# A change to a kernel

A Trainium2 kernel in raw Bass. Each change is traced through the code before it is run; then its result is given, and at the end why.

## The inputs

The reference program's inputs, by name, type and shape:

~~~text
x: float32 [4, 256, 128]
ctx_1024: float32 [4, 1601, 128]
L0_xattn_Wq: float32 [128, 128]
L0_xattn_bq: float32 [128]
L0_xattn_Wk: float32 [128, 128]
L0_xattn_bk: float32 [128]
L0_xattn_Wv: float32 [128, 128]
L0_xattn_bv: float32 [128]
L0_xattn_Wo: float32 [128, 128]
L0_xattn_bo: float32 [128]
L0_ffn_Wr: float32 [8, 128]
L0_ffn_W1: float32 [8, 128, 512]
L0_ffn_b1: float32 [8, 512]
L0_ffn_Wo: float32 [512, 128]
L0_ffn_bo: float32 [128]
L0_ffn_gamma: float32 [128]
L0_ffn_beta: float32 [128]
~~~

## The kernel

This version passes the check below. Parts that the changes do not touch are left out, as marked.

~~~python
from contextlib import ExitStack
import numpy as np
import concourse.bass as bass
from concourse import mybir
F32 = mybir.dt.float32
BF16 = mybir.dt.bfloat16
I32 = mybir.dt.int32
ALU = mybir.AluOpType
ACT = mybir.ActivationFunctionType
AX = mybir.AxisListType
P = 128
B, L, D = 4, 256, 128
NK = 1601
H, DH = 16, 8
TOPK = NK // 2
NI, NE = 512, 8
KC = 13
KR = NK - (KC - 1) * P
QT = L // P
G = 2 * QT
NG = B * H * QT // G
NT = B * H * QT
RING = 3
HR = 8
VD = DH + 1
CUT = 1024
PART = DH * 3
NSEG = 8
SEG = NK // NSEG
NV = 24
AIM = 8
LEAN = 0.2
SHIFT = 1.0
SLOPE = 1.0 / (2 * NK * 0.4)
STIFF0, STIFF1 = 400.0, 600.0
AIMED = float(NK - 2 * (TOPK - AIM))
XC = 4
XN = 4
BISECT = 48
BIG = 1e30
LOST = 1024.0
MOST = P * (int(LOST) + 1)
QSCALE = float(1.0 / np.sqrt(DH))
def build(nc, x, ctx, ctxT, WqT, bq, WkT, bk, WvT, bv, WoT, bo, WrT, W1, b1, Wf, bf, gamma, beta,
          ident_in, blocks_in, heads_in, ranks_in, firsts_in, picks_in, out):
    with ExitStack() as es:
        def sb(name, shape, dt=F32):
            return es.enter_context(nc.sbuf_tensor(name, shape, dt))
        def sem(name):
            return es.enter_context(nc.semaphore(name))
        k_parts = nc.dram_tensor("k_parts", [B * H * PART, NK], BF16).ap()
        q_parts = [nc.dram_tensor(f"q_parts{g}", [B * H * PART, L], BF16).ap() for g in range(3)]
        tops = nc.dram_tensor("tops", [NG, P, G * 2], BF16).ap()
        SN, PN = RING * G * NK, KC * L
        arena = sb("arena", [P, SN + 2 * PN])
        S = arena[:, 0:SN]
        PT = [arena[:, SN + i * PN:SN + (i + 1) * PN].rearrange("p (c q) -> p c q", c=KC) for i in range(2)]
        y = [sb(f"y{i}", [P, NK]) for i in range(2)]
        drop = [sb(f"drop{i}", [P, NK], BF16) for i in range(G)]
        signs = sb("signs", [P, G, NK], mybir.dt.int8)
        kst_flat = sb("kst", [P, HR * NK], BF16)
        kst = kst_flat[:].rearrange("p (a k) -> p a k", a=HR)
        qst = sb("qst", [P, HR, L], BF16)
        V_all = sb("V_all", [P, KC, B * H * VD])
        heads_q = sb("heads_q", [P, NG * G * VD])
        cand = sb("cand", [P, G, NSEG * 8])
        top = sb("top", [P, G, NV])
        hit = sb("hit", [P, G, NV - 1])
        pick = sb("pick", [P, 2 * G, NV - 1])
        sums = sb("sums", [P, 2 * G])
        thr4, nxt = sums[:, 0:G], sums[:, G:2 * G]
        found = sb("found", [P, G])
        c_one4 = sb("c_one4", [P, G])
        rank = sb("rank", [P, G])
        seg8 = sb("seg8", [P, G])
        bad = sb("bad", [P, G])
        bad2 = sb("bad2", [P, G])
        badf = sb("badf", [1, 1])
        badi = sb("badi", [1, G + 1], I32)
        mx = sb("mx", [P, G, 2])
        shift = sb("shift", [P, NT])
        unit = sb("unit", [P, NT])
        nunit = sb("nunit", [P, NT])
        base = sb("base", [P, NT])
        trial = sb("trial", [P, NT])
        thr = sb("thr", [P, NT])
        nmax = sb("nmax", [P, NT])
        sgn = [sb(f"sgn{i}", [P, NT]) for i in range(2)]
        c_neg = sb("c_neg", [P, G])
        f_off, w_off, i_off = (sb(n, [P, G]) for n in ("f_off", "w_off", "i_off"))
        slope, goal = sb("slope", [P, G]), sb("goal", [P, G])
        f_at = sb("f_at", [P, G])
        f_lo, f_hi, f_u, gain = (sb(n, [P, QT]) for n in ("f_lo", "f_hi", "f_u", "gain"))
        top_w = sb("top_w", [P, G])
        top_hl = sb("top_hl", [P, G, 2], BF16)
        lo, hi, mid, cnt, keep, w0, w1, w2 = (sb(n, [P, 1]) for n in ("lo", "hi", "mid", "cnt", "keep", "w0", "w1", "w2"))
        ident = sb("ident", [P, P])
        ident_b = sb("ident_b", [P, P], BF16)
        heads1 = sb("heads1", [P, H])
        ranks = sb("ranks", [P, NV - 1])
        firsts = sb("firsts", [P, NE])
        ones = sb("ones", [P, 1])
        wo = sb("wo", [P, D])
        wr = sb("wr", [P, NE])
        bqc, bkc = sb("bqc", [P, 1]), sb("bkc", [P, 1])
        bob, bfb, gab, beb = (sb(n, [P, D]) for n in ("bob", "bfb", "gab", "beb"))
        eps5, eps12 = sb("eps5", [P, 1]), sb("eps12", [P, 1])
        ps = es.enter_context(nc.psum_tensor("ps", [P, 8, 512], F32))
        psf = ps[:].rearrange("p a b -> p (a b)")
        used = [0]
        def carve(n, dt=F32):
            a = arena[:, used[0]:used[0] + n]
            used[0] += n
            if dt == BF16:
                a = a.bitcast(BF16)
            return a
# ... lines 117 to 143 left out
        T = QT * P
        def carve_from(slot):
            used[0] = slot * G * NK
        def each(n, m=B):
            return [carve(n) for _ in range(m)]
        def tiles(arr):
            return [a.rearrange("p (t d) -> p t d", t=QT) for a in arr]
# ... lines 151 to 167 left out
        assert used[0] <= 2 * G * NK
        assert NE + (NE + 2) // 3 < KC and NI == 4 * P and B == 4 and 3 * P <= (B - 1) * H * VD
        def w1_at(e, c):
            return (V_all[:, e, c * P:c * P + P] if c < 3 else
                    V_all[:, NE + e // 3, e % 3 * P:e % 3 * P + P])
        kfree = kst_flat[:].bitcast(F32)
# ... lines 174 to 214 left out
        s_stk = sem("s_stk")
        s_sc = sem("s_sc")
        s_ev = sem("s_ev")
        s_nm = sem("s_nm")
        s_cnt = [sem(f"s_cnt{i}") for i in range(4)]
        s_thr = [sem(f"s_thr{i}") for i in range(4)]
# ... lines 221 to 231 left out
        s_av = sem("s_av")
# ... lines 233 to 262 left out
        NW = 6
        NCONST = 11
        ps_heads = ps[:, 3, P:P + G * VD]
        ps_bad = ps[0:1, 7, 0:G]
        def ps_x(x):
            return psf[:, (4 + x % 2 * 2) * 512:(6 + x % 2 * 2) * 512]
        CHAIN = [0, 1, 2, 6]
        UP = [0, 0, 4, 0]
        def ps_chain(b):
            return ps[:, CHAIN[b], 0:T]
        def ps_up(b, c):
            return ps[:, UP[b] + c // 2, c % 2 * T:c % 2 * T + T]
        ps_down = ps[:, 7, 0:T]
        ps_mask = ps[:, 2, 0:T]
        def S_at(g, k, a=0, n=NK):
            at = (g % RING * G + k) * NK + a
            return S[:, at:at + n]
        def S_dyn(g, k):
            return S[:, bass.ds(k * NK + g % RING * G * NK, NK)]
        def col(t, n=1):
            return slice(t, t + n)
        def col_dyn(g, k):
            return bass.ds(k + g * G, 1)
        def stages(s):
            return [0 <= s - i < NG for i in range(5)] + [s + 1 < NG]
        block = es.enter_context(nc.Block())
        @block.sync
        def _(sp):
            def column(vec):
                return vec.rearrange("(p a) -> p a", a=1)
            full = (KC - 1) * P
            def stacked(n):
                if n >= HR:
                    sp.wait_ge(s_x, XN * (n - HR + 1))
                if n >= 1:
                    sp.wait_ge(s_stk, 96 * n)
                rows = slice(n * PART, (n + 1) * PART)
                for g in range(3):
                    at = slice(PART * g, PART * (g + 1))
                    sp.dma_start(kst[at, n % HR, :], k_parts[rows, :]).then_inc(s_stk, 16)
                    sp.dma_start(qst[at, n % HR, :], q_parts[g][rows, :]).then_inc(s_stk, 16)
            def highest(g):
                sp.wait_ge(s_tw, g + 1)
                sp.dma_start(tops[g], top_hl[:].rearrange("p k c -> p (k c)")).then_inc(s_tst, 16)
                sp.wait_ge(s_tst, 16 * (g + 1))
                if g >= 1:
                    sp.wait_ge(s_tld, 64 * g)
                for a in range(2):
                    for c in range(2):
                        sp.dma_start(qst[3 * PART + c:3 * PART + c + 1, (g * 2 + a) % HR, :].rearrange("o (t p) -> o t p", p=P),
                                     tops[g].rearrange("p (o k c) -> c o k p", o=1, c=2)[c, :, a * QT:(a + 1) * QT, :],
                                     allow_slow_non_contiguous=True).then_inc(s_tld, 16)
            def inputs(b):
                if b >= 2:
                    sp.wait_ge(s_m, b - 1)
                    sp.wait_ge(s_pxn, b - 1)
                i = b % 2
                sp.dma_start(cT[i], ctxT[b * D:b * D + D, :]).then_inc(s_pin[i], 16)
                sp.dma_start(xin[i], x[b * L:b * L + L, :].rearrange("(t p) d -> p t d", p=P)).then_inc(s_pin[i], 16)
                sp.dma_start(cx[i][:, 0:KC - 1, 0:D],
                             ctx[b * NK:b * NK + full, :].rearrange("(c p) d -> p c d", p=P)).then_inc(s_pin[i], 16)
                sp.dma_start(cx[i][0:KR, KC - 1, 0:D], ctx[b * NK + full:(b + 1) * NK, :]).then_inc(s_pin[i], 16)
# ... lines 325 to 358 left out
            def epilogue_loads(s):
                if s == NG - 1:
                    sp.wait_ge(s_av, NT // B * (B - 1))
                    sp.dma_start(V_all[:, 0:NE, 0:3 * P], W1[:, :, 0:3 * P].rearrange("e d n -> d e n")).then_inc(s_ew, 16)
                    for e in range(0, NE, 3):
# ... lines 364 to 392 left out
        def _(pool):
# ... lines 394 to 404 left out
            def highest(g):
                c = col(g * G, G)
                pool.wait_ge(s_nm, g + 1)
                if g >= 1:
                    pool.wait_ge(s_tst, 16 * g)
                pool.tensor_tensor(top_w[:], nmax[:, c], shift[:, c], ALU.add)
                pool.drain()
                pool.tensor_copy(top_hl[:, :, 0], top_w[:])
                pool.drain()
                pool.tensor_tensor(top_hl[:, :, 1], top_w[:], top_hl[:, :, 0], ALU.subtract).then_inc(s_tw, 1)
            def weigh(f, stiff):
                pool.tensor_tensor(i_off[:], f, f, ALU.mult)
                pool.drain()
                pool.tensor_scalar(i_off[:], i_off[:], stiff, None, ALU.add)
                pool.drain()
                pool.tensor_tensor(i_off[:], i_off[:], c_neg[:], ALU.pow)
                pool.drain()
                pool.tensor_tensor(w_off[:], f, i_off[:], ALU.mult)
                pool.drain()
            def first_step(g, h):
                pool.wait_ge(s_cnt[0], G * g + (h + 1) * QT)
                for j in range(QT):
                    t = g * G + h * QT + j
                    pool.tensor_scalar(trial[:, col(t)], sgn[0][:, col(t)], nunit[:, col(t)], base[:, col(t)],
                                       ALU.mult, ALU.add).then_inc(s_thr[1], 1)
            def after_first(g):
                pool.tensor_scalar(f_off[:], sgn[0][:, col(g * G, G)], -1.0, AIMED, ALU.mult, ALU.add)
                pool.drain()
                weigh(f_off[:], STIFF0)
            def gains(f, h):
                for j in range(QT):
                    k = h * QT + j
                    pool.tensor_scalar(gain[:, col(j)], f[:, col(k)], w_off[:, col(k)], 1.0, ALU.mult, ALU.add)
            def second_step(g, h):
                pool.wait_ge(s_cnt[1], G * g + (h + 1) * QT)
                c, k = col(g * G + h * QT, QT), col(h * QT, QT)
                pool.tensor_scalar(f_at[:, k], sgn[1][:, c], -1.0, AIMED, ALU.mult, ALU.add)
                pool.drain()
                gains(f_at, h)
                pool.tensor_tensor(f_u[:], f_at[:, k], unit[:, c], ALU.mult)
                pool.drain()
                pool.tensor_scalar(gain[:], gain[:], 0.4, 2.2, ALU.max, ALU.min)
                pool.drain()
                for j in range(QT):
                    t = g * G + h * QT + j
                    pool.tensor_scalar(trial[:, col(t)], f_u[:, col(j)], gain[:, col(j)], trial[:, col(t)],
                                       ALU.mult, ALU.add).then_inc(s_thr[2], 1)
                pool.tensor_tensor(slope[:, k], gain[:], unit[:, c], ALU.mult)
                pool.drain()
            def after_second(g):
                pool.tensor_tensor(goal[:], trial[:, col(g * G, G)], unit[:, col(g * G, G)], ALU.add)
                weigh(f_at[:], STIFF1)
            def third_step(g, h):
                pool.wait_ge(s_cnt[2], G * g + (h + 1) * QT)
                c, k = col(g * G + h * QT, QT), col(h * QT, QT)
                pool.tensor_scalar(f_off[:, k], sgn[0][:, c], -1.0, AIMED, ALU.mult, ALU.add)
                pool.tensor_scalar(f_lo[:], sgn[0][:, c], LEAN - 1, AIMED * (1 - LEAN), ALU.mult, ALU.add)
# ... lines 462 to 464 left out
                for j in range(QT):
                    pool.tensor_scalar(f_u[:, col(j)], f_lo[:, col(j)], f_hi[:, col(j)], slope[:, col(h * QT + j)],
                                       ALU.max, ALU.mult)
                pool.drain()
                pool.tensor_scalar(gain[:], gain[:], 0.4, 2.2, ALU.max, ALU.min)
                pool.drain()
                for j in range(QT):
                    t = g * G + h * QT + j
                    pool.tensor_scalar(trial[:, col(t)], f_u[:, col(j)], gain[:, col(j)], goal[:, col(h * QT + j)],
                                       ALU.mult, ALU.add).then_inc(s_thr[3], 1)
            def settle(g):
                n = NV - 1
                pool.wait_ge(s_top, g + 1)
                pool.tensor_tensor(hit[:], ranks[:].unsqueeze(1).broadcast_to([P, G, n]),
                                   rank[:].unsqueeze(2).broadcast_to([P, G, n]), ALU.subtract)
                pool.tensor_tensor(bad2[:], top[:, :, 1], trial[:, col(g * G, G)], ALU.subtract)
                pool.drain()
                pool.tensor_scalar(hit[:], hit[:], 0.0, None, ALU.is_equal)
                pool.tensor_scalar(bad2[:], bad2[:], 0.0, None, ALU.is_lt)
                pool.drain()
                pool.tensor_tensor(pick[:, 0:G, :], hit[:], top[:, :, 0:n], ALU.mult)
                pool.tensor_tensor(pick[:, G:2 * G, :], hit[:], top[:, :, 1:n + 1], ALU.mult)
                pool.drain()
                while n > 3:
                    m = (n + 1) // 2
                    pool.tensor_tensor(pick[:, :, 0:n - m], pick[:, :, 0:n - m], pick[:, :, m:n], ALU.add)
# ... lines 491 to 496 left out
                pool.tensor_tensor(bad[:], seg8[:], thr4, ALU.subtract)
                pool.tensor_scalar(found[:], thr4, 0.0, None, ALU.is_gt)
                pool.tensor_tensor(thr[:, col(g * G, G)], thr4, c_one4[:], ALU.mult)
                pool.tensor_tensor(nxt, nxt, thr4, ALU.subtract)
                pool.drain()
                pool.tensor_scalar(bad[:], bad[:], 0.0, None, ALU.is_lt)
                pool.tensor_scalar(nxt, nxt, 0.0, None, ALU.is_equal)
                pool.drain()
                pool.tensor_tensor(bad[:], bad[:], bad2[:], ALU.mult)
# ... lines 506 to 512 left out
            for s in range(NG + 4):
# ... lines 514 to 533 left out
                if s == NG:
                    pool.wait_ge(s_epk, 16)
                    pool.tensor_copy(picks_b, picks).then_inc(s_epb, 1)
            pool.wait_ge(s_msk, NT)
            for h in range(B):
                pool.wait_ge(s_xn, h + 1)
                for dst, src, vec in ((xnb, xn2, bfb), (x1b, x1, beb)):
                    pool.tensor_tensor(dst[h].rearrange("p (n d) -> p n d", n=QT),
                                       src[h].rearrange("p (n d) -> p n d", n=QT),
                                       vec[:].unsqueeze(1).broadcast_to([P, QT, D]), ALU.add).then_inc(s_ads, 1)
        @block.scalar
        def _(act):
            act.wait_ge(s_cset1, 1)
            act.wait_ge(s_w, 16 * NW)
            for b in range(B + 1):
                if b < B:
                    act.wait_ge(s_pst, b + 1)
                    act.activation(rstd, agg[:, :, 1], ACT.Sqrt, bias=eps5[:]).then_inc(s_psd, 1)
                if b > 0:
                    act.wait_ge(s_kr, b)
                    act.activation(kp[(b - 1) % 2][1], kres, ACT.Copy).then_inc(s_k1, 1)
                if b < B:
                    act.wait_ge(s_k, b + 1)
                    if b >= 2:
                        act.wait_ge(s_pout[b % 2], 12 * 16)
                        act.wait_ge(s_kr, b - 1)
                    act.activation(kf[b % 2], psf[:, 0:NK], ACT.Identity, bias=bkc[:])
                    act.activation(kp[b % 2][0], psf[:, 0:NK], ACT.Identity, bias=bkc[:]).then_inc(s_kc, 1)
                if b > 0:
                    act.wait_ge(s_vmc, b)
                    act.activation(sig, var, ACT.Sqrt).then_inc(s_sg, 1)
                if b < B:
                    act.wait_ge(s_pxt, b + 1)
                    act.activation(xnT, ps[:, 6, 0:L], ACT.Copy).then_inc(s_pxc, 1)
            act.wait_ge(s_st0, B)
            def count(g, r, k):
                t = g * G + k
                if r == 0:
                    if k == 0 and g >= 1:
                        act.wait_ge(s_cnt[3], G * g)
                    act.wait_ge(s_ev, 2 * t + 2)
                else:
                    act.wait_ge(s_thr[r], t + 1)
                act.activation(signs[:, k, :], S_at(g, k), ACT.Sign, bias=trial[:, col(t)], scale=-1.0,
                               accum_out=sgn[r % 2][:, col(t)]).then_inc(s_cnt[r], 1)
            def weights(g, i):
                x = g * 2 * XN + i
                h, j = i // XN, i % XN
                if j == 0 and g >= 1:
                    act.wait_ge(s_av, (g - 1) * G + (h + 1) * QT)
                act.wait_ge(s_x, x + 1)
                n, m = (XC, P) if j < XN - 1 else (KC - XC * j, KR)
                act.activation(PT[h][0:m, XC * j:XC * j + n, :],
                               ps_x(x)[0:m, 0:n * L].rearrange("p (c q) -> p c q", c=n), ACT.Exp).then_inc(s_exp, 1)
            def heads_back(h):
                act.wait_ge(s_hb, h + 1)
                act.activation(ecnT[h], ps_chain(h), ACT.Copy).then_inc(s_hc, 1)
            def deviation(h):
                act.wait_ge(s_st1, h + 1)
                act.activation(estd[h], eag[h][:, :, 1], ACT.Sqrt, bias=eps5[:]).then_inc(s_sd1, 1)
            def normed_T(h):
                act.wait_ge(s_xt, h + 1)
                act.activation(xnT2[h], ps_chain(h), ACT.Copy).then_inc(s_xc, 1)
            def choice_T(h):
                act.wait_ge(s_ot, h + 1)
                act.activation(oneT_b[h], ps_chain(h)[0:NE, :], ACT.Copy)
                act.activation(oneT[h], ps_chain(h)[0:NE, :], ACT.Copy).then_inc(s_oc, 1)
            def gelu(h):
                act.wait_ge(s_xu, NE * (h + 1))
                for c in range(NI // P):
                    act.activation(hT[h][:, c, :], ps_up(h, c), ACT.Gelu).then_inc(s_gl, 1)
            def last_deviation(h):
                act.wait_ge(s_st2, h + 1)
                act.activation(estd[h], eag[h][:, :, 1], ACT.Sqrt, bias=eps12[:]).then_inc(s_sd2, 1)
            def early_parts(s, k):
                for b in range(B - 1):
                    if (s, k) == (NG, 1):
                        heads_back(b)
                    if (s, k) == (NG, 2):
                        deviation(b)
                    if (s, k) == (NG, 3):
                        normed_T(b)
                    if (s, k) == (NG + 1, 0):
                        choice_T(b)
                if (s, k) == (NG + 3, 0):
                    gelu(0)
            for s in range(NG + 4):
# ... lines 621 to 624 left out
                for i in range(2 * XN):
                    if on[3]:
                        weights(s - 3, i)
                    if on[1] and i < 6:
                        count(s - 1, 1 + i // 2, i % 2 * 2)
                        count(s - 1, 1 + i // 2, i % 2 * 2 + 1)
                    if s >= NG and i % 2 == 1:
                        early_parts(s, i // 2)
            heads_back(3)
# ... lines 634 to 641 left out
        def _(pe):
            pe.wait_ge(s_w, 16 * NW)
            def values(b, first, last, done):
                if first == 0:
                    pe.wait_ge(s_pin[b % 2], 64 * (b // 2 + 1))
                    if b > 0:
                        pe.wait_ge(s_vbc, b)
                else:
                    pe.wait_ge(s_vac, b + 1)
                for c in range(first, last):
                    m = P if c < KC - 1 else KR
                    mm = pe.matmul(ps[0:m, 4 + (c - first) // 4, (c - first) % 4 * D:(c - first) % 4 * D + D],
                                   cT[b % 2][:, c * P:c * P + m], wv, start=True, stop=True)
                mm.then_inc(done, 1)
            def keys(b, first):
                if b > 0:
                    pe.wait_ge(s_kc, b)
                for c in range(first, first + 2):
                    n = min(512, NK - 512 * c)
                    mm = pe.matmul(ps[:, c, 0:n], wk, cT[b % 2][:, 512 * c:512 * c + n], start=True, stop=True)
                if first == 2:
                    mm.then_inc(s_k, 1)
            def moments_by_k(b):
                pe.wait_ge(s_mc, b + 1)
                pe.matmul(ps[:, 7, 0:D], gram[:, 0:D], wk, start=True, stop=True)
                pe.matmul(ps[0:1, 7, D:2 * D], gram[:, D:D + 1], wk, start=True, stop=True)
                pe.matmul(ps[:, 7, 2 * D:2 * D + 1], wk, gram[:, D:D + 1], start=True, stop=True).then_inc(s_mk2, 1)
            def covariance(b):
                pe.wait_ge(s_mk2c, b + 1)
                pe.matmul(ps[:, 7, 0:D], wk, t1, start=True, stop=False)
                pe.matmul(ps[:, 7, 0:D], krow[0:1, :], nkrow[0:1, :], start=False, stop=True).then_inc(s_cv, 1)
            def spread(b):
                pe.wait_ge(s_cvc, b + 1)
                pe.wait_ge(s_qp, b + 1)
                pe.matmul(ps[:, 6, 0:L], cov, qf[b % 2], start=True, stop=True).then_inc(s_z, 1)
            def variance(b):
                pe.wait_ge(s_zc, b + 1)
                for t in range(QT):
                    q = slice(t * P, t * P + P)
                    pe.matmul(ps[:, 7, t * 32:t * 32 + H], zq[:, q], heads1[:], start=True, stop=True)
                    mm = pe.matmul(ps[:, 7, t * 32 + H:t * 32 + 2 * H], qf[b % 2][:, q], mb, start=True, stop=True)
                mm.then_inc(s_vm, 1)
            def queries(b):
                pe.wait_ge(s_pxn, b + 1)
                for t in range(QT):
                    mm = pe.transpose(ps[:, 6, t * P:t * P + P], xn[:, t, :], ident[:])
                mm.then_inc(s_pxt, 1)
                if b == 0:
                    pe.wait_ge(s_cset1, 1)
                else:
                    pe.wait_ge(s_vmc, b)
                for c in range(KC):
                    m = P if c < KC - 1 else KR
                    mm = pe.matmul(ps[:, 7, 0:D + 1], cx[b % 2][0:m, c, 0:D], cx[b % 2][0:m, c, :],
                                   start=(c == 0), stop=(c == KC - 1))
                mm.then_inc(s_m, 1)
                pe.wait_ge(s_pxc, b + 1)
                pe.matmul(ps[:, 6, 0:L], wq, xnT, start=True, stop=True).then_inc(s_q, 1)
            for b in range(B + 1):
                if b < B:
# ... lines 702 to 719 left out
            def weights(g, i):
                x = g * 2 * XN + i
                h, j = i // XN, i % XN
                n = g * 2 + h
                if i == 0:
                    pe.wait_ge(s_tld, 64 * (g + 1))
                if x >= 2:
                    pe.wait_ge(s_exp, x - 1)
                if j == 0:
                    pe.wait_ge(s_msk, (n + 1) * QT)
                for c in range(XC * j, min(XC * j + XC, KC)):
                    m = P if c < KC - 1 else KR
                    q = (c - XC * j) * L
                    pe.matmul(ps_x(x)[0:m, q:q + L], kst[0:3 * PART + 2, n % HR, c * P:c * P + m],
                              qst[0:3 * PART + 2, n % HR, :], start=True, stop=False)
                    for t in range(QT):
                        mm = pe.matmul(ps_x(x)[0:m, q + t * P:q + t * P + P], drop[h * QT + t][:, c * P:c * P + m],
                                       ident_b[:], start=False, stop=(t == QT - 1))
                mm.then_inc(s_x, 1)
            def head(g, k):
                h = k // QT
                n = g * 2 + h
                pe.wait_ge(s_exp, (n + 1) * XN)
                if k == 0 and g >= 1:
                    pe.wait_ge(s_ao, g)
                for c in range(KC):
                    m = P if c < KC - 1 else KR
                    mm = pe.matmul(ps_heads[:, k * VD:k * VD + VD], PT[h][0:m, c, k % QT * P:k % QT * P + P],
                                   V_all[0:m, c, n * VD:n * VD + VD],
                                   start=(c == 0), stop=(c == KC - 1))
                mm.then_inc(s_av, 1)
            def marks(g):
                pe.wait_ge(s_badr, g + 1)
                pe.matmul(ps_bad, ones[:], bad[:], start=True, stop=True).then_inc(s_badc, 1)
            def scores(s, k):
                t = s * G + k
                n = s * 2 + k // QT
                if k % QT == 0:
                    pe.wait_ge(s_stk, 96 * (n + 1))
                for piece in range(2):
                    if t >= 1:
                        pe.wait_ge(s_ev, 2 * t - 1 + piece)
                    a, e = (0, CUT) if piece == 0 else (CUT, NK)
                    while a < e:
                        m = min(512, e - a)
                        mm = pe.matmul(psf[:, a:a + m], qst[0:3 * PART, n % HR, k % QT * P:k % QT * P + P],
                                       kst[0:3 * PART, n % HR, a:a + m], start=True, stop=True)
                        a += m
                    mm.then_inc(s_sc, 1)
            def heads_back(h):
                pe.wait_ge(s_hn, h + 1)
                if h == 3:
                    pe.wait_ge(s_exp, 2 * XN * NG)
                for t in range(QT):
                    mm = pe.transpose(ps_chain(h)[:, t * P:t * P + P], ecn[h][:, t * P:t * P + P], ident[:])
                mm.then_inc(s_hb, 1)
            def project(h):
                pe.wait_ge(s_hc, h + 1)
                for t in range(QT):
                    mm = pe.matmul(ps_chain(h)[:, t * P:t * P + P], ecnT[h][:, t * P:t * P + P], wo[:],
                                   start=True, stop=True)
                mm.then_inc(s_wo, 1)
            def normed_T(h):
                pe.wait_ge(s_xn, h + 1)
                for t in range(QT):
                    mm = pe.transpose(ps_chain(h)[:, t * P:t * P + P], xn2[h][:, t * P:t * P + P], ident[:])
                mm.then_inc(s_xt, 1)
            def route(h):
                pe.wait_ge(s_xc, h + 1)
                for t in range(QT):
                    mm = pe.matmul(ps_chain(h)[:, t * NE:t * NE + NE], xnT2[h][:, t * P:t * P + P], wr[:],
                                   start=True, stop=True)
                mm.then_inc(s_rt, 1)
            def choice_T(h):
                pe.wait_ge(s_one, h + 1)
                for t in range(QT):
                    mm = pe.transpose(ps_chain(h)[0:NE, t * P:t * P + P], eone[h][:, t, :], ident[:])
                mm.then_inc(s_ot, 1)
            def mask(h, e):
                if h + e == 0:
                    pe.wait_ge(s_epb, 1)
                if e == 0:
                    pe.wait_ge(s_oc, max(h + 1, 3))
                if h + e > 0:
                    pe.wait_ge(s_xm, h * NE + e)
                pe.matmul(ps_mask, picks_b[:, e * P:e * P + P], oneT_b[h], start=True, stop=True).then_inc(s_mk, 1)
            def up(h, e):
                if e == 0:
# ... lines 808 to 821 left out
                for c in range(NI // P):
                    mm = pe.matmul(ps_up(h, c), w1_at(e, c), xm[e % 2][:, 0:T],
                                   start=False, stop=(e == NE - 1 and c % 2 == 1))
                mm.then_inc(s_xu, 1)
            def down(h):
                pe.wait_ge(s_gl, NI // P * (h + 1))
                if h == 0:
                    pe.wait_ge(s_exp, 2 * XN * NG)
                else:
                    pe.wait_ge(s_st2, h)
                for t in range(QT):
                    for c in range(NI // P):
                        mm = pe.matmul(ps_down[:, t * P:t * P + P], hT[h][:, c, t * P:t * P + P], wfs[:, c, :],
                                       start=(c == 0), stop=(c == NI // P - 1))
                mm.then_inc(s_dn, 1)
            def early_parts(s, k):
                for b in range(B - 1):
                    if (s, k) == (NG, 0):
                        heads_back(b)
                    if (s, k) == (NG, 1):
                        project(b)
                    if (s, k) == (NG, 2):
                        normed_T(b)
                    if (s, k) == (NG, 3):
                        route(b)
                if (s, k) == (NG + 1, 0):
                    for b in range(B - 1):
                        choice_T(b)
                if s == NG + 1 and k > 0:
                    up(0, k - 1)
                if s == NG + 2:
                    up(0, 3 + k)
                if (s, k) == (NG + 3, 0):
                    up(0, 7)
            scores(0, 0)
            for s in range(NG + 4):
                on = stages(s)
                if s == NG:
                    pe.wait_ge(s_ev, 2 * NT)
                if on[3]:
                    marks(s - 3)
                if on[4]:
                    head(s - 4, 2)
                if on[3]:
                    weights(s - 3, 0)
                if on[4]:
                    head(s - 4, 3)
                if on[3]:
                    weights(s - 3, 1)
                if on[0]:
                    scores(s, 1)
                if s >= NG:
                    early_parts(s, 0)
                if on[3]:
                    weights(s - 3, 2)
                    weights(s - 3, 3)
                if on[0]:
                    scores(s, 2)
                if s >= NG:
                    early_parts(s, 1)
                if on[3]:
                    head(s - 3, 0)
                    head(s - 3, 1)
                    weights(s - 3, 4)
                    weights(s - 3, 5)
                if on[0]:
                    scores(s, 3)
                if s >= NG:
                    early_parts(s, 2)
                if on[3]:
                    weights(s - 3, 6)
                    weights(s - 3, 7)
                if on[5]:
                    scores(s + 1, 0)
                if s >= NG:
# ... lines 897 to 918 left out
        def _(dve):
            dve.wait_ge(s_cset1, 1)
            def x_statistics(b):
                dve.wait_ge(s_pin[b % 2], 64 * (b // 2 + 1))
                for t in range(QT):
                    dve.bn_stats(stats[:, t, :], xin[b % 2][:, t, :])
                dve.drain()
                for t in range(QT):
                    ins = dve.bn_aggr(agg[:, t, :], stats[:, t, :])
                ins.then_inc(s_pst, 1)
            def norm_x(b):
                dve.wait_ge(s_psd, b + 1)
                dve.reciprocal(rstd, rstd)
                dve.drain()
                for t in range(QT):
                    ins = dve.tensor_scalar(xn[:, t, :], xin[b % 2][:, t, :], agg[:, t, 0:1], rstd[:, t:t + 1],
                                            ALU.subtract, ALU.mult)
                ins.then_inc(s_pxn, 1)
            def copy_values(b, first, last, ready, done):
                n = min(last, KC - 1) - first
                vps = psf[:, 4 * 512:4 * 512 + 8 * D].rearrange("p (c d) -> p c d", c=8)
                dve.wait_ge(ready, b + 1)
                heads = lambda a: a.rearrange("p (a d) -> p a d", d=DH)
# ... lines 942 to 949 left out
            def copy_moments_by_k(b):
                dve.wait_ge(s_mk2, b + 1)
                dve.tensor_copy(t1, ps[:, 7, 0:D])
                dve.tensor_copy(krow[0:1, :], ps[0:1, 7, D:2 * D])
                dve.tensor_scalar(nkrow[0:1, :], ps[0:1, 7, D:2 * D], -1.0, None, ALU.mult)
                dve.tensor_tensor(kb, ps[:, 7, 2 * D:2 * D + 1], bkc[:], ALU.add)
                dve.drain()
                dve.tensor_scalar(mb, heads1[:], kb, None, ALU.mult).then_inc(s_mk2c, 1)
            def mask_covariance(b):
                dve.wait_ge(s_cv, b + 1)
                dve.tensor_tensor(cov, ps[:, 7, 0:D], blocks, ALU.mult).then_inc(s_cvc, 1)
            def copy_spread(b):
                dve.wait_ge(s_z, b + 1)
                dve.tensor_tensor(zq, ps[:, 6, 0:L], qf[b % 2], ALU.mult).then_inc(s_zc, 1)
            def copy_variance(b):
                dve.wait_ge(s_vm, b + 1)
                st = ps[:, 7, 0:QT * 32].rearrange("p (t s) -> p t s", t=QT)
                dve.tensor_copy(mean, st[:, :, H:2 * H])
                dve.tensor_scalar(var, st[:, :, 0:H], 0.0, None, ALU.max).then_inc(s_vmc, 1)
            def search_starts(b):
                dve.wait_ge(s_sg, b + 1)
                c = bass.ds(b * H * QT, H * QT)
                by_t = lambda arr: arr[:, c].rearrange("p (h t) -> p t h", t=QT)
                dve.tensor_scalar(by_t(unit), sig, SLOPE, None, ALU.mult)
                dve.tensor_scalar(by_t(nunit), sig, -SLOPE, None, ALU.mult)
                dve.tensor_scalar(by_t(base), sig, SHIFT + SLOPE * AIMED, None, ALU.mult)
                dve.tensor_scalar(by_t(trial), sig, SHIFT, None, ALU.mult)
                dve.scalar_tensor_tensor(by_t(shift), sig, SHIFT, mean, ALU.mult, ALU.subtract).then_inc(s_st0, 1)
            def key_residual(b, i):
                if i == 0:
                    dve.wait_ge(s_kc, b + 1)
                    dve.tensor_tensor(kres, kf[b % 2], kp[b % 2][0], ALU.subtract).then_inc(s_kr, 1)
                else:
                    dve.wait_ge(s_k1, b + 1)
                    dve.tensor_tensor(kp[b % 2][2], kres, kp[b % 2][1], ALU.subtract).then_inc(s_kp, 1)
            def query_parts(b):
                dve.wait_ge(s_m, b + 1)
                dve.tensor_scalar(gram, ps[:, 7, 0:D + 1], 1.0 / NK, None, ALU.mult).then_inc(s_mc, 1)
                dve.wait_ge(s_q, b + 1)
                if b >= 2:
# ... lines 990 to 1029 left out
            def select(g, k):
                t = g * G + k
                dve.wait_ge(s_cnt[3], t + 1)
                sc = S_at(g, k)
                dve.scalar_tensor_tensor(y[k % 2][:], sc, trial[:, col(t)], sc, ALU.is_le, ALU.mult)
            def candidates(k):
                dve.drain()
                for i in range(NSEG):
                    e = (i + 1) * SEG if i < NSEG - 1 else NK
                    dve.max(cand[:, k, 8 * i:8 * i + 8], y[k % 2][:, i * SEG:e])
# ... lines 1040 to 1055 left out
            def bisect(g, k):
                sc = S_dyn(g, k)
                top_s = nmax[:, col_dyn(g, k)]
                dve.tensor_scalar(y[1][:], sc, 1.0, None, ALU.mult, ALU.min, accum_out=lo[:])
                dve.tensor_scalar(mid[:], top_s, -1.0, None, ALU.mult)
                dve.drain()
                dve.tensor_tensor(hi[:], mid[:], lo[:], ALU.subtract)
                dve.tensor_tensor(w0[:], mid[:], top_s, ALU.max)
                dve.drain()
                dve.tensor_tensor(hi[:], hi[:], mid[:], ALU.add)
# ... lines 1066 to 1068 left out
                with dve.Fori(0, BISECT):
                    dve.tensor_tensor(mid[:], lo[:], hi[:], ALU.add)
                    dve.drain()
                    dve.tensor_scalar(mid[:], mid[:], 0.5, None, ALU.mult)
                    dve.drain()
                    dve.tensor_scalar(y[1][:], sc, mid[:], None, ALU.is_ge, ALU.add, accum_out=cnt[:])
                    dve.drain()
                    dve.tensor_scalar(keep[:], cnt[:], TOPK - 0.5, None, ALU.is_ge)
                    dve.drain()
                    dve.tensor_scalar(w0[:], keep[:], 1.0, BIG, ALU.subtract, ALU.mult)
# ... lines 1079 to 1082 left out
                    dve.drain()
                    dve.tensor_tensor(lo[:], lo[:], w0[:], ALU.max)
                    dve.scalar_tensor_tensor(w2[:], keep[:], BIG, w2[:], ALU.mult, ALU.add)
                    dve.drain()
                    dve.tensor_tensor(hi[:], hi[:], w2[:], ALU.min)
                    dve.drain()
            def break_tie(g, k, above, under):
                sc = S_dyn(g, k)
                dve.tensor_scalar(y[1][:], sc, hi[:], None, above, ALU.add, accum_out=cnt[:])
                dve.drain()
                dve.tensor_scalar(keep[:], cnt[:], -1.0, float(TOPK), ALU.mult, ALU.add)
# ... lines 1094 to 1106 left out
            def heads_out(g):
                dve.wait_ge(s_av, G * (g + 1))
                dve.tensor_copy(heads_q[:, g * G * VD:(g + 1) * G * VD], ps_heads).then_inc(s_ao, 1)
            def by_tile(a):
                return a.rearrange("p (n d) -> p n d", d=D)
            def divide(h):
                a = h * H * QT
                dve.drain()
                dve.wait_ge(s_ao, NG // B * (h + 1))
                hq = heads_q[:, a * VD:(a + H * QT) * VD].rearrange("p (a t d) -> p t a d", t=QT, d=VD)
                dve.reciprocal(rz[h].rearrange("p (t a) -> p t a", t=QT), hq[:, :, :, DH])
                dve.drain()
                for t in range(QT):
                    ins = dve.tensor_tensor(ecn[h][:, t * P:t * P + P].rearrange("p (a d) -> p a d", d=DH),
                                            hq[:, t, :, 0:DH],
                                            rz[h][:, t * H:t * H + H].unsqueeze(2).broadcast_to([P, H, DH]), ALU.mult)
                ins.then_inc(s_hn, 1)
            def statistics(src, h):
                for t in range(QT):
                    dve.bn_stats(est[h][:, t, :], src[h][:, t * P:t * P + P])
                dve.drain()
                for t in range(QT):
                    ins = dve.bn_aggr(eag[h][:, t, :], est[h][:, t, :])
                return ins
            def residual(h):
                dve.wait_ge(s_exb, h + 1)
                dve.wait_ge(s_wo, h + 1)
                dve.tensor_tensor(x1[h], ps_chain(h), xb[h], ALU.add)
                dve.drain()
                statistics(x1, h).then_inc(s_st1, 1)
            def norm(h):
                dve.wait_ge(s_sd1, h + 1)
                dve.reciprocal(estd[h], estd[h])
                dve.drain()
                for t in range(QT):
                    q = slice(t * P, t * P + P)
                    ins = dve.tensor_scalar(xn2[h][:, q], x1[h][:, q], eag[h][:, t, 0:1], estd[h][:, t:t + 1],
                                            ALU.subtract, ALU.mult)
                ins.then_inc(s_xn, 1)
            def choose(h):
                logits = ps_chain(h)[:, 0:QT * NE].rearrange("p (t e) -> p t e", e=NE)
                top1 = emx[h].unsqueeze(2).broadcast_to([P, QT, NE])
                dve.wait_ge(s_rt, h + 1)
                dve.tensor_reduce(emx[h], logits, AX.X, ALU.max)
                dve.drain()
                dve.tensor_tensor(elog[h], logits, top1, ALU.is_equal)
                dve.drain()
                dve.tensor_tensor(elog[h], elog[h], firsts[:].unsqueeze(1).broadcast_to([P, QT, NE]), ALU.mult)
                dve.drain()
                dve.tensor_reduce(emx[h], elog[h], AX.X, ALU.max)
                dve.drain()
                dve.tensor_tensor(eone[h], elog[h], top1, ALU.is_equal).then_inc(s_one, 1)
            def tokens(h, e):
                if h * NE + e >= 2:
                    dve.wait_ge(s_xu, h * NE + e - 1)
                dve.wait_ge(s_mk, h * NE + e + 1)
                dve.wait_ge(s_xc, h + 1)
                dve.tensor_tensor(xm[e % 2][:, 0:T], ps_mask, xnT2[h], ALU.mult).then_inc(s_xm, 1)
            def add_up(h):
                dve.wait_ge(s_ads, 2 * h + 2)
                dve.wait_ge(s_dn, h + 1)
                dve.tensor_tensor(ey[h], ps_down, xnb[h], ALU.add)
                dve.drain()
                statistics(ey, h).then_inc(s_st2, 1)
            def finish(h):
                dve.wait_ge(s_sd2, h + 1)
                dve.reciprocal(estd[h], estd[h])
                dve.drain()
                for t in range(QT):
                    q = slice(t * P, t * P + P)
                    dve.tensor_scalar(ey[h][:, q], ey[h][:, q], eag[h][:, t, 0:1], estd[h][:, t:t + 1],
                                      ALU.subtract, ALU.mult)
                dve.drain()
                dve.tensor_tensor(by_tile(ey[h]), by_tile(ey[h]), gab[:].unsqueeze(1).broadcast_to([P, QT, D]), ALU.mult)
                dve.drain()
                dve.tensor_tensor(ey[h], ey[h], x1b[h], ALU.add).then_inc(s_fin, 1)
            def early_parts(s, k):
                for b in range(B - 1):
                    if (s, k) == (NG, 0):
                        divide(b)
                    if (s, k) == (NG, 1):
                        residual(b)
                    if (s, k) == (NG, 2):
                        norm(b)
                    if (s, k) == (NG + 1, 0):
                        choose(b)
                if s == NG + 1 and k > 0:
                    tokens(0, k - 1)
                if s == NG + 2:
                    tokens(0, 3 + k)
                if (s, k) == (NG + 3, 0):
                    tokens(0, 7)
            def evict(s, k):
                t = s * G + k
                for piece in range(2):
                    a, n = (0, CUT) if piece == 0 else (CUT, NK - CUT)
                    dve.wait_ge(s_sc, 2 * t + piece + 1)
                    if piece == 1 and k == 2 and s >= 3:
                        dve.wait_ge(s_av, (s - 3) * G + 2)
                    dve.tensor_scalar(S_at(s, k, a, n), psf[:, a:a + n], shift[:, col(t)], None,
                                      ALU.add, ALU.max, accum_out=mx[:, k, piece:piece + 1]).then_inc(s_ev, 1)
            def highest(s):
                dve.drain()
                dve.tensor_tensor(nmax[:, col(s * G, G)], mx[:, :, 0], mx[:, :, 1], ALU.max)
                dve.drain()
                dve.tensor_scalar(nmax[:, col(s * G, G)], nmax[:, col(s * G, G)], -1.0, None,
                                  ALU.mult).then_inc(s_nm, 1)
            def verify(g):
                dve.wait_ge(s_badc, g + 1)
                dve.tensor_copy(badi[:, 0:G], ps_bad)
                dve.tensor_reduce(badf[:], ps_bad, AX.X, ALU.add)
                dve.drain()
                dve.tensor_copy(badi[:, G:G + 1], badf[:])
                dve.drain()
                rows = dve.value_load(badi[0:1, G:G + 1], min_val=0, max_val=G * MOST)
                with dve.If(rows > 0):
                    with dve.Fori(0, G) as k:
                        mine = dve.value_load(badi[0:1, bass.ds(k, 1)], min_val=0, max_val=MOST)
                        with dve.If(mine >= int(LOST)):
                            bisect(g, k)
                            break_tie(g, k, ALU.is_ge, ALU.is_lt)
                        with dve.Else():
                            with dve.If(mine > 0):
                                dve.tensor_copy(lo[:], thr[:, col_dyn(g, k)])
                                dve.tensor_copy(hi[:], thr[:, col_dyn(g, k)])
                                dve.drain()
                                break_tie(g, k, ALU.is_gt, ALU.is_le)
            def mask(g, k):
                if g >= 1:
                    dve.wait_ge(s_x, (2 * (g - 1) + k // QT + 1) * XN)
                dve.tensor_scalar(drop[k][:], S_at(g, k), thr[:, col(g * G + k)], -BIG,
                                  ALU.is_lt, ALU.mult).then_inc(s_msk, 1)
            for s in range(NG + 4):
                on = stages(s)
                if on[2]:
                    select(s - 2, 0)
                if on[3]:
                    verify(s - 3)
                    mask(s - 3, 0)
                    mask(s - 3, 1)
                if on[2]:
                    candidates(0)
                if on[4]:
# ... lines 1250 to 1303 left out
def kernel(**inputs):
# ... lines 1305 to 1309 left out
    arrays = {
# ... lines 1311 to 1320 left out
        "ident": np.eye(P, dtype=np.float32),
        "blocks": (head_of[:, None] == head_of[None, :]).astype(np.float32),
        "heads": (head_of[:, None] == np.arange(H)[None, :]).astype(np.float32),
        "ranks": np.tile(np.arange(1, NV, dtype=np.float32), (P, 1)),
        "firsts": np.tile(np.arange(NE, 0, -1, dtype=np.float32), (P, 1)),
# ... lines 1326 to 1328 left out
    for name in arrays:
        arrays[name] = np.ascontiguousarray(arrays[name])
        args.append(nc.dram_tensor(f"in_{name}", arrays[name].shape, F32, kind="ExternalInput").ap())
    args.append(nc.dram_tensor("out", (B * L, D), F32, kind="ExternalOutput").ap())
# ... lines 1333 to 1336 left out
~~~

## The check

Each version is built for the chip and then run in the instruction-level simulator with its race detector on. The run must end, and the outputs must be finite and agree with the reference within bounds. A version can fail by a data race, a semaphore race, a deadlock, NaN or inf, wrong values, a read of memory that it has not written, or a refusal by the build. The simulator fills memory that was never written with NaN and refuses most reads of bytes that still belong to an earlier tile. The race detector takes semaphore waits and drains, with what follows from them, as order. Queue order serves between TensorE's matmuls and transposes, except in the row-tile case below; on another engine it does not order a compute instruction's write after an earlier compute instruction's read, whatever the distance. It also counts as data races, when nothing orders them, two engines on one PSUM bank and 32-partition quadrant, reads included; two matmuls from different row tiles of one tiling mode into one bank and quadrant; and two Pool instructions in which different Q7 cores both read or both write the same 16 partitions, the cores being counted from each operand's start partition. A wait on an engine's compute instruction covers its earlier compute instructions. Most reads of SBUF or PSUM bytes last written under another tensor's name are refused, padding included.

## Change 1, to the kernel above

~~~diff
--- before.py
+++ after.py
@@ -23,7 +23,6 @@
 RING = 3
 HR = 8
 VD = DH + 1
-CUT = 1024
 PART = DH * 3
 NSEG = 8
 SEG = NK // NSEG
@@ -77,7 +76,7 @@
         bad2 = sb("bad2", [P, G])
         badf = sb("badf", [1, 1])
         badi = sb("badi", [1, G + 1], I32)
-        mx = sb("mx", [P, G, 2])
+        mx = sb("mx", [P, 2, G])
         shift = sb("shift", [P, NT])
         unit = sb("unit", [P, NT])
         nunit = sb("nunit", [P, NT])
@@ -571,7 +570,7 @@
                 if r == 0:
                     if k == 0 and g >= 1:
                         act.wait_ge(s_cnt[3], G * g)
-                    act.wait_ge(s_ev, 2 * t + 2)
+                    act.wait_ge(s_ev, t + 1)
                 else:
                     act.wait_ge(s_thr[r], t + 1)
                 act.activation(signs[:, k, :], S_at(g, k), ACT.Sign, bias=trial[:, col(t)], scale=-1.0,
@@ -756,16 +755,13 @@
                 n = s * 2 + k // QT
                 if k % QT == 0:
                     pe.wait_ge(s_stk, 96 * (n + 1))
-                for piece in range(2):
-                    if t >= 1:
-                        pe.wait_ge(s_ev, 2 * t - 1 + piece)
-                    a, e = (0, CUT) if piece == 0 else (CUT, NK)
-                    while a < e:
-                        m = min(512, e - a)
-                        mm = pe.matmul(psf[:, a:a + m], qst[0:3 * PART, n % HR, k % QT * P:k % QT * P + P],
-                                       kst[0:3 * PART, n % HR, a:a + m], start=True, stop=True)
-                        a += m
-                    mm.then_inc(s_sc, 1)
+                if t >= 1:
+                    pe.wait_ge(s_ev, t)
+                for a in range(0, NK, 512):
+                    m = min(512, NK - a)
+                    mm = pe.matmul(psf[:, a:a + m], qst[0:3 * PART, n % HR, k % QT * P:k % QT * P + P],
+                                   kst[0:3 * PART, n % HR, a:a + m], start=True, stop=True)
+                mm.then_inc(s_sc, 1)
             def heads_back(h):
                 pe.wait_ge(s_hn, h + 1)
                 if h == 3:
@@ -857,7 +853,7 @@
             for s in range(NG + 4):
                 on = stages(s)
                 if s == NG:
-                    pe.wait_ge(s_ev, 2 * NT)
+                    pe.wait_ge(s_ev, NT)
                 if on[3]:
                     marks(s - 3)
                 if on[4]:
@@ -1198,19 +1194,14 @@
                     tokens(0, 7)
             def evict(s, k):
                 t = s * G + k
-                for piece in range(2):
-                    a, n = (0, CUT) if piece == 0 else (CUT, NK - CUT)
-                    dve.wait_ge(s_sc, 2 * t + piece + 1)
-                    if piece == 1 and k == 2 and s >= 3:
-                        dve.wait_ge(s_av, (s - 3) * G + 2)
-                    dve.tensor_scalar(S_at(s, k, a, n), psf[:, a:a + n], shift[:, col(t)], None,
-                                      ALU.add, ALU.max, accum_out=mx[:, k, piece:piece + 1]).then_inc(s_ev, 1)
+                dve.wait_ge(s_sc, t + 1)
+                if k == 2 and s >= 3:
+                    dve.wait_ge(s_av, (s - 3) * G + 2)
+                dve.tensor_scalar(S_at(s, k), psf[:, 0:NK], shift[:, col(t)], None,
+                                  ALU.add, ALU.max, accum_out=mx[:, s % 2, col(k)]).then_inc(s_ev, 1)
             def highest(s):
                 dve.drain()
-                dve.tensor_tensor(nmax[:, col(s * G, G)], mx[:, :, 0], mx[:, :, 1], ALU.max)
-                dve.drain()
-                dve.tensor_scalar(nmax[:, col(s * G, G)], nmax[:, col(s * G, G)], -1.0, None,
-                                  ALU.mult).then_inc(s_nm, 1)
+                dve.tensor_scalar(nmax[:, col(s * G, G)], mx[:, s % 2, :], -1.0, None, ALU.mult).then_inc(s_nm, 1)
             def verify(g):
                 dve.wait_ge(s_badc, g + 1)
                 dve.tensor_copy(badi[:, 0:G], ps_bad)
~~~

### Trace

1. Hunks in order.
 - The constant `CUT` goes.
 - `mx` changes from `[P, G, 2]` to `[P, 2, G]`, the same 32 bytes per partition.
 - ACT `count` waits `s_ev >= t + 1` in place of `2 * t + 2`.
 - PE `scores` does four matmuls over `psf[:, 0:NK]` (banks 0-3), with one wait `s_ev >= t` and one increment of `s_sc`.
 - PE at `s == NG` waits `s_ev >= NT` in place of `2 * NT`.
 - DVE `evict` is one instruction over banks 0-3, accumulating into `mx[:, s % 2, col(k)]`. Its waits are `s_sc >= t + 1` and, for k == 2 and s >= 3, `s_av`.
 - DVE `highest` loses the max and one drain, and negates `mx[:, s % 2, :]` into `nmax`.

2. Shapes. NG = 4·16·2/4 = 32, G = 4, NT = 128. `range(0, NK, 512)` gives a = 0, 512, 1024, 1536 with m = 512, 512, 512, 65. Each product stays in one bank; the old split at 1024 gave the same four. `mx[:, s % 2, col(k)]` is [P,1], as the old accumulator slice was. `mx[:, s % 2, :]` is [P,4], matching `nmax[:, col(s * G, G)]`. The single DVE read crosses four PSUM banks. The Trainium skill says trn2 allows one instruction to read several banks, and the old piece already spanned two. The output is fp32 in SBUF, so the PSUM write rules do not enter.

3. Counts. Old: two `s_sc` and two `s_ev` per t. New: one each.
 - t = 0: no PE wait; `s_sc` becomes 1; `evict(0,0)` waits 1; `s_ev` becomes 1; ACT `count` at t = 0 waits 1.
 - t = 1: PE waits `s_ev >= 1`, then `s_sc` is 2 and evict waits 2.
 - t = 50: PE waits 50, evict waits 51, count waits 51.
 - t = 127: PE waits 127, `s_sc` is 128, `s_ev` ends at 128 = NT, which is the wait at `s == NG`.

 `s_sc` rises only on the PE and `s_ev` only on the DVE. Matmuls complete in order, so the increment on the last one covers the other three. No printed wait on either semaphore keeps an old number.

4. Does `scores` overwrite a bank still being read? PE writes banks 0-3 for t after `pe.wait_ge(s_ev, t)`, which is the full eviction of t - 1. The old first piece waited only for half. The new wait is at least as strong for every bank, and closes this.

5. Bank 3 is shared: scores take columns 0-64 and `ps_heads = ps[:, 3, P:P + G * VD]` takes columns 128-163. A DVE read during a PE head write would be a conflict even at disjoint columns. Take s = 10.
 - `scores(10,2)` is followed on PE by `head(7,0)` and `head(7,1)`. `evict(10,2)` waits `s_av >= (10-3)*4+2 = 30`, exactly the count after `head(7,1)`. Closed.
 - Could `head(7,0)` meet `evict(10,1)`? `scores(10,2)` precedes it on PE and waited `s_ev >= 42`, covering t = 41. Closed.
 - `evict(10,3)` waits `s_sc >= 44`, posted after both heads. PE's next bank 3 user is `scores(11,0)`, which waits `s_ev >= 44`. `head(7,2)` is later still. Closed.
 - `evict(10,0)` against `head(6,2)` and `head(6,3)`: these follow `scores(10,0)` on PE without waiting for `s_ev`, so separation depends on `heads_out(6)` (`s_av >= 28`) coming before `evict(10,0)` on DVE. That placement is in the left-out lines after `if on[4]:`. What can be compared is the access itself: the old second piece read the same bank 3 after the same last score matmul at the same DVE position. The fused instruction adds banks 0-1, which no head matmul touches. No new overlap arises here.

6. Does moving the `s_av` wait ahead of the whole `evict(s,2)` close a cycle? With s = 10 it needs `head(7,0)` and `head(7,1)`. On PE these follow `scores(10,2)`, which needs `s_ev >= 42`, and `weights(7,0..3)`. Those need `mask(7,0)` and `mask(7,1)`, printed early in DVE stage 10, and ACT exponentials. `head(7,0)` needs `s_exp >= 60`, i.e. ACT `weights(7,3)`. Before that ACT runs `count(9,...)` for rounds 1 to 3, which need Pool steps on group 9. None asks for any part of `evict(10,2)`: the `s_ev` consumers here, `count` and `scores`, asked for full evictions, except the first score piece, which asked for half of t - 1. For t = 43 that piece came after the heads in PE order. No cycle.

7. The other widened wait: evict columns 0-1023 now wait for all four matmuls of t. Those need `s_ev >= t` and nothing from evict t. At s = 3, `evict(3,2)` waits `s_av >= 2`, met by `head(0,0)` and `head(0,1)` in PE stage 3. At s = 31 the number is 114, met in stage 31. Both are reachable.

8. S reuse. `evict(s,k)` writes slot s % 3, the slot of group s - 3, read by `mask(s - 3, k)` on the same DVE. Queue order does not protect a write after a read. Could the fusion lose an ordering enjoyed only by the second half? That half gained the second `s_sc` wait and possibly `s_av`; the fused instruction has both. The first half had fewer waits and sat at the same point, so its protection carries over too.

9. `mx` hazards. RAW: four evictions write `mx[:, s % 2, 0..3]`, then `highest(s)` begins with `dve.drain()`. WAR: the second drain used to follow the read of `mx`; now the last instruction of `highest(s)` reads it. `evict(s+1,0)` writes the other half: for s = 4 the read is of half 0 and the write to half 1. `evict(6,0)` returns to half 0, and `highest(5)` with its drain lies between. The same drain covers the WAW from `evict(4,k)` to `evict(6,k)`. Closed.

10. Did the removed drain protect anything else? Before it stood only the removed `tensor_tensor` after the retained drain, so every earlier DVE access (`y`, `cand`, `thr`) is still fenced by the first drain. The last instruction writes `nmax` and increments `s_nm` as before. Pool's `highest` waits `s_nm >= g + 1` before reading `nmax`.

11. Values: a max over 1601 columns equals the max of two partial maxima, and negation follows. `shift` is added to each element as before. `start=True` on scores clears the bits of bank 3, but each head group runs its 13 matmuls on PE without a score in between, so no sum is cut.

12. Weighing: counts, shapes and double buffering all close. The riskiest access is the fused bank 0-3 read at k == 2 beside `head(s-3,0)` and `head(s-3,1)`. The line that closes it is `dve.wait_ge(s_av, (s - 3) * G + 2)`, now ahead of the whole read, with no cycle found. Remaining doubt lies in left-out lines that could use `CUT`, `mx` or old counts. The forecast is a pass.

Verdict before the run: it passes the check (chance of passing: 93 in 100).

### Result

The version passed the check. It also gave the right result on a Trainium2 chip.

## Why change 1 passed

A near version failed with a data race:

~~~text
RaceCondition: Single-core race (core 0)
WRITE(mx) without proper synchronization with prior op READ(mx) which is DVE instruction #174, but this WRITE is only synchronized with DVE instructions through #173.
Prior Instruction I-12864 : DVE TensorScalarPtr out=[dt.float32@nmax_set:[[128, 128], [1, 4]]] in=[dt.float32@mx_set:[[4, 128], [1, 4]], -1] op0=AluOpType.mult reverse0=False op1=AluOpType.bypass reverse1=False apply_transpose=False is_tensor_scalar_addr=False is_scalar_tensor_tensor=False is_tensor_tensor_scan=False negate_second_output=False  update:S[s_nm]++1
[cut]
~~~

From that version to this one:

~~~diff
--- before.py
+++ after.py
@@ -77,5 +77,5 @@
         badf = sb("badf", [1, 1])
         badi = sb("badi", [1, G + 1], I32)
-        mx = sb("mx", [P, G])
+        mx = sb("mx", [P, 2, G])
         shift = sb("shift", [P, NT])
         unit = sb("unit", [P, NT])
@@ -1199,8 +1199,8 @@
                     dve.wait_ge(s_av, (s - 3) * G + 2)
                 dve.tensor_scalar(S_at(s, k), psf[:, 0:NK], shift[:, col(t)], None,
-                                  ALU.add, ALU.max, accum_out=mx[:, col(k)]).then_inc(s_ev, 1)
+                                  ALU.add, ALU.max, accum_out=mx[:, s % 2, col(k)]).then_inc(s_ev, 1)
             def highest(s):
                 dve.drain()
-                dve.tensor_scalar(nmax[:, col(s * G, G)], mx[:], -1.0, None, ALU.mult).then_inc(s_nm, 1)
+                dve.tensor_scalar(nmax[:, col(s * G, G)], mx[:, s % 2, :], -1.0, None, ALU.mult).then_inc(s_nm, 1)
             def verify(g):
                 dve.wait_ge(s_badc, g + 1)
~~~

The easy place to break is `mx`. Four evictions fill it, `highest(s)` reads it, and the next stage's evictions write it again on the same engine. The check's rule decides: queue order on DVE does not order a write after an earlier read, whatever the distance.

In the kernel, `highest` read `mx` with `tensor_tensor`, and the `dve.drain()` behind it fenced that read. The change removes this drain, so the last instruction of `highest(s)` is now itself the reader.

The near version kept one `mx` of `[P, G]`. Its message names the read, the `mult` by -1 that updates `s_nm`, as DVE instruction #174, and a WRITE(mx) synchronized only through #173. The writer is not printed; it is likely the first eviction of the next group, through `accum_out=mx[:, col(k)]`.

`accum_out=mx[:, s % 2, col(k)]` sends that write to the other half. Half 0, read by `highest(4)`, is next written by `evict(6,0)`, and the `dve.drain()` opening `highest(5)` lies between. The opening drain also orders each group's writes before its own read.

The counts agree: one `s_sc` and one `s_ev` per t, 128 in all. The bank 3 read still waits for `(s - 3) * G + 2` heads when k is 2.

The trace in hindsight. The forecast was right. Step 9 decided it: it found the reader left without a drain, the two halves, and the drain in `highest(5)`.

One statement in step 6 is false: "Before that ACT runs `count(9,...)` for rounds 1 to 3". Before `weights(7,3)`, at i = 3, the loop has run i = 0, 1, 2, which is round 1 for all four k and round 2 for k = 0 and 1. Round 3 comes at i = 4 and 5. The absence of a cycle still stands.

Step 5 left the order of `heads_out(6)` and `evict(10,0)` to left-out lines, and step 8 rested on protection carried over from the old first half. The pass settles both for the simulator, as it does the doubt about left-out uses of `CUT` or old counts.

To carry over. When a merge of instructions removes an intermediate step and its drain on DVE, check which read that drain fenced and whether the next write to the same buffer now follows it with only queue order. With two alternating halves, check that a drain or a covering wait falls between a half's read and its next write.
